# A change to a kernel

A Trainium2 kernel in raw Bass for eight cores. Each change is traced through the code before it is run; then its result is given, and at the end why.

## The inputs

From the reference program:

~~~python
kernel_name = 'mk_perceiver_d1_seqx_r2_5f099f'
~~~

The reference program's inputs, by name, type and shape, before any split over the cores:

~~~text
x: float32 [32, 64, 512]
ctx_512: float32 [32, 512, 256]
L0_xattn_Wq: float32 [512, 512]
L0_xattn_bq: float32 [512]
L0_xattn_Wk: float32 [256, 512]
L0_xattn_bk: float32 [512]
L0_xattn_Wv: float32 [256, 512]
L0_xattn_bv: float32 [512]
L0_attn_Wq: float32 [512, 512]
L0_attn_bq: float32 [512]
L0_attn_gq: float32 [512]
L0_attn_betaq: float32 [512]
L0_attn_Wk: float32 [512, 512]
L0_attn_bk: float32 [512]
L0_attn_gk: float32 [512]
L0_attn_betak: float32 [512]
L0_attn_Wv: float32 [512, 512]
L0_attn_bv: float32 [512]
L0_attn_gv: float32 [512]
L0_attn_betav: float32 [512]
L0_attn_Wfq: float32 [512, 512]
L0_attn_bfq: float32 [512]
L0_attn_Wfk: float32 [512, 512]
L0_attn_bfk: float32 [512]
L0_attn_ga: float32 [512]
L0_attn_ba: float32 [512]
L0_attn_W1: float32 [512, 2048]
L0_attn_b1: float32 [2048]
L0_attn_W2: float32 [2048, 512]
L0_attn_b2: float32 [512]
L0_ffn_gate_w: float32 [512, 8]
L0_ffn_experts: float32 [8, 512, 512]
~~~

## The kernel

This version passes the check below. Parts that the changes do not touch are left out, as marked.

~~~python
import concourse.bass as bass
from concourse import mybir
from contextlib import ExitStack
CORES = 8
B, NQ, D = 32, 64, 512
BC = B // CORES
NK, KD = 512, 256
H, DH = 16, 32
MLP = 2048
E, SLOTS = 8, 8
P = 128
TOK = BC * NQ
T = TOK // P
BPT = P // NQ
DC, CC, KC = D // P, KD // P, NK // P
HC = P // DH
KVW = P + HC
ROWB = BC * HC
LN_EPS, GATE_MIN, DEN_EPS = 1e-5, 1e-6, 1e-6
SINKHORN_ROUNDS = 8
BS = BPT * SLOTS
R = T * E
UNIT = 1024
STAGES, RING = 8, 8
LAG = 3
U_XQ, U_XK, U_XV, U_Q, U_K, U_V, U_FQ, U_FK, U_MLP = 0, 2, 3, 4, 6, 8, 10, 12, 14
MLP_UNITS = MLP // 256
# ... lines 28 to 30 left out
MLP_ORDER = _order
U_W1 = [U_MLP + MLP_ORDER.index(("w1", u)) for u in range(MLP_UNITS)]
U_W2 = [U_MLP + MLP_ORDER.index(("w2", u)) for u in range(MLP_UNITS)]
EARLY = 3
SKEW = 4
U_EXP = U_MLP + 2 * MLP_UNITS
GATHERED = 5
DENSE = E - GATHERED
U_GATHERED = U_EXP + 2 * DENSE
UNITS = U_EXP + 2 * E
ROUTED = GATHERED * BS
WHOLE = 4
PARTED = GATHERED - WHOLE
PIECES = WHOLE // PARTED
WIDTH = D // PIECES
EXPERT_ORDER = [(e, t) for t in range(T) for e in range(DENSE)]
ADD_ORDER = [EXPERT_ORDER.index((e, t)) for e in range(DENSE) for t in range(T)]
CONST_COLS = {}
_at = 0
for _name, _width in [("ident", P), ("block_mask", KVW), ("off_batch", TOK), ("head_of_row", H), ("row_to_feature", P),
                      ("row_is_bc", BC * DC), ("same_batch", P), ("slot_code", P), ("token_id", 1), ("probe_mask", HC),
                      ("ones", P), ("bias_sign", 1), ("bias_low", 1)]:
    CONST_COLS[_name] = (_at, _at + _width)
    _at += _width
CONST_WIDTH = _at
ROWS = ["gq", "betaq", "gk", "betak", "gv", "betav", "ga", "ba"]
BIASES = ["x_bv", "bq", "bk", "bv", "bfk", "b2"]
COLS = ["x_bq", "x_bk", "bfq", "bfk"]
COL_WIDTH = len(COLS) * DC + MLP // P + DC * E
QUADS = 4
POOL_UNITS = {0, 2, 3, 4, 5, 6, 8, 9, 10, 11, 12, 17, 18, 19} | {u for u in range(20, U_EXP) if u % 3 == 2}
BORROWED = (U_EXP, U_EXP + 1)
NATIVE = frozenset(U_W1[:EARLY])
LOADED = list(range(U_FQ)) + [U_FK, U_FK + 1, U_FQ, U_FQ + 1] + list(range(U_MLP, U_GATHERED))
SPLIT = [u for u in LOADED if u not in NATIVE]
RINGED = [u for u in SPLIT if u not in BORROWED]
FINISHED = list(range(U_FQ)) + [U_FQ, U_FQ + 1, U_FK, U_FK + 1] + list(range(U_MLP, U_GATHERED))
def slot_of(u):
    return RINGED.index(u) % RING
def freed_by(u):
    if u in BORROWED:
        return U_FK + 1
    n = RINGED.index(u)
    return RINGED[n - RING] if n >= RING else -1
def finished(u):
    return FINISHED.index(u) + 1
def splittable(done):
    if done < U_W1[EARLY]:
        return max(STAGES + done, STAGES + U_FK + 1)
    return max(u for u in range(U_GATHERED) if all(freed_by(v) <= done for v in SPLIT if v <= u))
def split_upto(u):
    return SPLIT[:SPLIT.index(u) + 1]
def stage_slot(n):
    return n % STAGES
def in_stage(u):
    return stage_slot(SPLIT.index(u))
def second_half(j):
    return stage_slot(len(SPLIT) + j)
def build(nc, d, out):
    fp32 = mybir.dt.float32
    f32r = mybir.dt.float32r
    bf16 = mybir.dt.bfloat16
    u32 = mybir.dt.uint32
    ALU = mybir.AluOpType
    ACT = mybir.ActivationFunctionType
    AX = mybir.AxisListType.X
    PARTS = ((0, 0), (0, 1), (1, 0))
    ctx = ExitStack()
    with ctx:
        def sb(name, shape, dt=fp32):
            return ctx.enter_context(nc.sbuf_tensor(name, shape, dt))
        def sem(name):
            return ctx.enter_context(nc.semaphore(name))
# ... lines 104 to 122 left out
        G_SLOTS = 4
# ... lines 124 to 131 left out
        HALF = BC * NK * CC
        ctxs = area[:, 0:HALF].rearrange("p (b k c) -> p b k c", b=BC, k=KC)
        ctxT = area[:, HALF:2 * HALF].rearrange("p (c b k) -> p c b k", c=CC, b=BC)
        W = T * D
        at = [0]
        def place(width):
            at[0] += width
            return area[:, at[0] - width:at[0]]
# ... lines 140 to 146 left out
        DENSE_PRODUCTS = DENSE * T
        KEPT = DENSE_PRODUCTS - 4
# ... lines 149 to 176 left out
        lneg = sb("lneg", [P, T, 2])
        lsm = sb("lsm", [P, T, 4])
        s0in = sb("s0in", [P, T, BPT * DC])
        den = sb("den", [P, T, DC, HC])
        gates = sb("gates", [P, R])
        top_v = sb("top_v", [P, BPT, SLOTS])
        top_i = sb("top_i", [P, BPT, SLOTS], u32)
        top_f = sb("top_f", [P, BS])
        best = sb("best", [P, 2, T])
        spare = probs[:, :, :].rearrange("p t k -> p (t k)")
        chosen = spare[:, 0:T * ROUTED].rearrange("p (t r) -> p t r", t=T)
        won = spare[:, T * ROUTED:T * ROUTED + 2 * T * P].rearrange("p (g t r) -> p g t r", g=2, t=T)
        raw_T = xn.rearrange("p t (c q) -> p t c q", c=DC)
        spare_T = pT[:, :, :, :].rearrange("p t k q -> p (t k q)")
        routed = (spare_T[:, 0:D], spare_T[:, D:D + WIDTH])
        def native(u):
            return (g32.rearrange("p s f q -> p (s f q)"), spare, spare_T)[U_W1.index(u)]
        def half(u, w):
            if u in BORROWED:
                return (qT, kT)[u - U_EXP][:, w].rearrange("p c q -> p (c q)")
            return ring[:, slot_of(u), w, :]
        gate_of = sb("gate_of", [P, R])
        NORMS = ["x", "x1", "q", "k", "v", "o", "y"]
        bn = {n: sb("bn_" + n, [P, T, 6]) for n in NORMS}
        mv = {n: sb("mv_" + n, [P, T, 2]) for n in NORMS}
        var_eps = {n: sb("var_eps_" + n, [P, T]) for n in NORMS}
        rstd = {n: sb("rstd_" + n, [P, T]) for n in NORMS}
        banks = ctx.enter_context(nc.psum_tensor("banks", [P, 8, 512], fp32))
        col_inv = banks[:, 1, 2 * R:3 * R]
        row_sum = banks[:, 1, 3 * R:3 * R + T]
        XT_BANKS = {"x": (2, 3), "x1": (2, 3), "o": (6, 4), "y": (6, 7)}
        XT_NTH = {"x": 0, "x1": 1, "o": 2, "y": 3}
        GATE_BANK = 0
        RAW_BANK = 1
        S0_BANKS = (3, 5)
        XQ_BANKS, XK_BANKS = (0, 1, 6, 7), slice(0, 2)
        Q_BANKS, K_BANKS, V_BANKS = (0, 4), (1, 5), (6, 2)
        QT_BANKS, KT_BANKS = (7, 3), (0, 4)
        LOGIT_BANKS, FK_BANKS = QT_BANKS, K_BANKS
        FQ_BANKS = (5, 4)
        KV_PAIRS = ((0, 6), (2, 4))
        ND_PAIRS = (0, 2)
        ON_BANKS = (7, 5)
        H1_BANKS = (0, 1, 7, 5)
        EXPERT_BANKS = (4, 5, 6, 7)
        GATHER_BANKS, ROUTED_BANKS, WON_BANK = (0, 2), (3, 0), 1
        SCATTERS = [(0, 0, PIECES), (1, 0, PIECES // 2), (1, PIECES // 2, PIECES)]
        def piece(n):
            return slice(n * WIDTH, (n + 1) * WIDTH)
        def scattered(t, a, b):
            return banks[:, t * PIECES + a:t * PIECES + b, 0:WIDTH]
        def bank(k):
            return banks[:, k, :]
        def two_banks(k):
            return banks[:, k:k + 2, 0:2 * KVW].rearrange("p a (k w) -> p a k w", k=2)
        def split(ap, n):
            return ap.rearrange("p (a b) -> p a b", a=n)
        def bc(ap, n, shape):
            return ap.unsqueeze(n).broadcast_to(shape)
        def chunks(ap):
            return split(ap, 2)
        def logits_of(t):
            b = bank(LOGIT_BANKS[t])
            return b[:, 0:P], b[:, P:P + 1]
        def scores_of(t):
            b = bank(LOGIT_BANKS[t])
            return b[:, 2 * P:2 * P + H], b[:, 3 * P:3 * P + BPT * DC]
        def q_bank(f):
            return bank(XQ_BANKS[f])[:, 0:TOK]
        def tile_cols(t):
            return slice(t * P, (t + 1) * P)
        in_x = [sem(f"in_x{t}") for t in range(T)]
        in_ident, in_const, in_cols, in_rows, in_bias = (
            sem(n) for n in ("in_ident", "in_const", "in_cols", "in_rows", "in_bias"))
# ... lines 251 to 255 left out
        unit_mm = sem("unit_mm")
# ... lines 257 to 274 left out
        ones_set, zero_done = sem("ones_set"), sem("zero_done")
        tanh_0, tanh_q, pq_ready = sem("tanh_0"), sem("tanh_q"), sem("pq_ready")
        tanh_k, pk_ready = sem("tanh_k"), sem("pk_ready")
        pm_ready, lg_mm, lm_ready, exp_ready = sem("pm_ready"), sem("lg_mm"), sem("lm_ready"), sem("exp_ready")
# ... lines 279 to 290 left out
        def wait_low(eng, u):
            on_pool = u in POOL_UNITS
            eng.wait_ge(lo_pool if on_pool else lo_dve, len([v for v in split_upto(u) if (v in POOL_UNITS) == on_pool]))
        def wait_high(eng, u):
            eng.wait_ge(hi_split, len(split_upto(u)))
        def wait_unit(eng, u):
            if u in NATIVE:
                eng.wait_ge(in_native, 16 * (U_W1.index(u) + 1))
            else:
                eng.wait_ge(in_unit[in_stage(u)], 16 * (SPLIT.index(u) // STAGES + 1))
        NTH = {"x_v": 1, "q": 2, "k": 3, "v": 4, "fk": 5, "w2": 6, "experts": 7}
        LAST_UNIT = {"x_v": U_XV, "q": U_Q + 1, "k": U_K + 1, "v": U_V + 1, "fk": U_FK + 1, "w2": U_EXP - 1}
        def wait_tile(eng, n, t):
            if t == 0:
                eng.wait_ge(tile0_mm, NTH[n])
            else:
                eng.wait_ge(unit_mm, finished(LAST_UNIT[n]))
        def whole(i, j):
            if i == 0:
                return rows[:, 2 * j:2 * j + 2, :] if j < WHOLE else held[:, j - WHOLE]
            return split(stage[:, second_half(j), :], 2)
        def wait_expert(eng, e, t):
            if t == 0:
                eng.wait_ge(tile0_mm, NTH["experts"] + e)
            else:
                eng.wait_ge(unit_mm, U_EXP + 2 * (e + 1))
        def low(eng, u):
            wait_high(eng, u)
            return eng.tensor_tensor(half(u, 1), stage[:, in_stage(u), :], half(u, 0).bitcast(fp32), ALU.subtract)
        block = ctx.enter_context(nc.Block())
        @block.sync
        def _(sp):
            def unit(u):
                if u in NATIVE:
                    if u == U_W1[0]:
                        sp.wait_ge(pT_mm, T)
                        sp.wait_ge(pv_mm, T)
                    sp.dma_start(native(u), d["weights"][u]).then_inc(in_native, 16)
                else:
                    n = SPLIT.index(u)
                    if n >= STAGES:
                        wait_low(sp, SPLIT[n - STAGES])
                    sp.dma_start(stage[:, in_stage(u), :], d["weights"][u]).then_inc(in_unit[in_stage(u)], 16)
# ... lines 334 to 357 left out
            for j in range(GATHERED):
                sp.dma_start(whole(0, j), d["weights"][U_GATHERED + j].rearrange("p (k f) -> p k f", k=2))\
                    .then_inc(in_gathered[0], 16)
            for j in range(GATHERED):
                wait_low(sp, SPLIT[len(SPLIT) + j - STAGES])
                sp.dma_start(whole(1, j), d["weights"][U_GATHERED + GATHERED + j].rearrange("p (k f) -> p k f", k=2))\
                    .then_inc(in_gathered[1], 16)
            for n, (t, a, b) in enumerate(SCATTERS):
# ... lines 366 to 370 left out
        def _(pool):
            count = [0]
            def edge(ins):
                ins.then_inc(pool_chain, 1)
                count[0] += 1
                return count[0]
            def rsqrt(n, t):
                pool.wait_ge(mv_ready[n], t + 1)
                v = edge(pool.tensor_scalar(var_eps[n][:, t:t + 1], mv[n][:, t, 1:2], LN_EPS, None, ALU.add))
                pool.wait_ge(pool_chain, v)
                pool.tensor_tensor(rstd[n][:, t:t + 1], var_eps[n][:, t:t + 1], minus_half[:, :], ALU.pow)\
                    .then_inc(rstd_ready[n], 1)
            done = [0]
            def lows(upto):
                for u in split_upto(upto)[done[0]:]:
                    if u in POOL_UNITS:
                        low(pool, u).then_inc(lo_pool, 1)
                done[0] = len(split_upto(upto))
            def add_norm(t):
                pool.wait_ge(norm_ready["x1"], t + 1)
                pool.tensor_tensor(res[:, t, :], res[:, t, :], xn[:, t, :], ALU.add).then_inc(xn_added[t], 1)
            v = edge(pool.memset(minus_half[:, :], -0.5))
# ... lines 393 to 396 left out
            lows(4)
            rsqrt("x1", 0)
            lows(6)
            rsqrt("x1", 1)
            pool.wait_ge(pv_mm, T)
            pool.memset(sv[:, :, :, P:KVW], 1.0).then_inc(ones_set, 1)
            def residual(t):
                pool.wait_ge(norm_ready["o"], t + 1)
                pool.wait_ge(xn_added[t], 1)
                pool.tensor_tensor(res[:, t, :], res[:, t, :], on[:, t, :], ALU.add).then_inc(res_ready, 1)
# ... lines 407 to 424 left out
            residual(1)
            pool.wait_ge(unit_mm, finished(U_W1[EARLY - 1]))
            pool.memset(won, 0.0).then_inc(won_zeroed, 1)
            lows(U_EXP - 1)
# ... lines 429 to 431 left out
        def _(act):
            done = [0]
            def highs(upto):
                upto = split_upto(min(upto, U_GATHERED - 1))
                for u in upto[done[0]:]:
                    wait_unit(act, u)
                    if freed_by(u) >= 0:
                        act.wait_ge(unit_mm, finished(freed_by(u)))
                    act.copy(half(u, 0), stage[:, in_stage(u), :]).then_inc(hi_split, 1)
                done[0] = max(done[0], len(upto))
            def high_halves(dst, t, bk, mm, nth, ready):
                act.wait_ge(mm, nth)
                for i in range(2):
                    act.copy(dst[:, 0, 2 * i:2 * i + 2, tile_cols(t)], split(bank(bk), DC)[:, 2 * i:2 * i + 2, :])\
                        .then_inc(ready, 1)
            def norm_high(n, t):
                high_halves(xT, t, XT_BANKS[n][t], xT_mm, XT_NTH[n] * T + t + 1, xT_hi)
            highs(0)
            norm_high("x", 0)
# ... lines 451 to 463 left out
            def cross_probs(t):
                act.wait_ge(abias_ready, t + 1)
                act.activation(probs[:, t, :], bank(6 + t), ACT.Exp, bias=abias[:, t:t + 1],
                               accum_out=lsum[:, t:t + 1]).then_inc(probs_ready, 1)
            def probs_copy(t):
                act.wait_ge(pT_mm, t + 1)
                act.copy(pT[:, t], split(bank(2 + t), KC)).then_inc(pT_ready, 1)
            def attended_copy(t):
                act.wait_ge(pv_mm, t + 1)
                act.wait_ge(rl_ready, t + 1)
                act.activation(o32[:, t, :], bank(t)[:, 0:KD], ACT.Copy, scale=rl[:, t:t + 1]).then_inc(o_ready, 1)
            def attended_high(t):
                act.wait_ge(oT_mm, t + 1)
                act.copy(oT[:, 0, :, tile_cols(t)], split(bank(2 + t)[:, 0:CC * P], CC)).then_inc(oT_hi, 1)
# ... lines 478 to 492 left out
            attended_high(1)
            norm_high("x1", 0)
            highs(8)
            norm_high("x1", 1)
            highs(9)
            def queries_high(t):
                high_halves(qT, t, QT_BANKS[t], QT_mm, t + 1, QT_hi)
            def keys_high(t):
                high_halves(kT, t, KT_BANKS[t], KT_mm, t + 1, KT_hi)
            def probe_exp(t):
                act.wait_ge(lm_ready, t + 1)
                lw, s0_exp = logits_of(t)
                act.activation(lw, lw, ACT.Exp, bias=lneg[:, t, 1:2], accum_out=lsm[:, t, 0:1])
                act.activation(s0_exp, lneg[:, t, 1:2], ACT.Exp).then_inc(exp_ready, 1)
            def key_features(t):
                wait_tile(act, "fk", t)
                act.activation(pk[:, t, :], bank(FK_BANKS[t]), ACT.Tanh).then_inc(tanh_k, 1)
            def query_features(u):
                act.wait_ge(unit_mm, finished(U_FQ + u))
                halves = chunks(bank(FQ_BANKS[u]))
                for o in range(2):
                    f = 2 * u + o
                    ins = act.activation(halves[:, o, :], halves[:, o, :], ACT.Tanh, bias=col["bfq"][:, f:f + 1])
                ins.then_inc(tanh_q, 1)
                act.wait_ge(tanh_q, u + 1)
                act.activation(pqT[:, 2 * u:2 * u + 2, :], halves, ACT.Identity, bias=1.0).then_inc(pq_ready, 1)
            def second_blocks(t):
                act.wait_ge(kv_mm, t + 1)
                for h in range(HC):
                    act.activation(kv[:, t * BPT + 1, :, h * DH:(h + 1) * DH].rearrange("p (a k) w -> p a k w", a=2),
                                   two_banks(KV_PAIRS[t][1])[:, :, :, h * DH:(h + 1) * DH], ACT.Copy,
                                   scale=c["block_mask"][:, P + h:P + h + 1]).then_inc(kv_block, 1)
            def attended_T(t):
                act.wait_ge(xn_added[t], 1)
                act.wait_ge(xT_mm, XT_NTH["o"] * T + t + 1)
                act.copy(raw_T[:, t], split(bank(XT_BANKS["o"][t]), DC)).then_inc(a32_ready, 1)
            queries_high(0)
            highs(12)
            keys_high(0)
            highs(13)
            queries_high(1)
            highs(11)
            probe_exp(0)
            key_features(0)
            keys_high(1)
            highs(U_W1[3])
            query_features(0)
            second_blocks(0)
            probe_exp(1)
            highs(U_W1[3] + 1)
            query_features(1)
            highs(U_W1[3] + 2)
            key_features(1)
            attended_T(0)
            second_blocks(1)
            norm_high("o", 0)
            highs(U_W1[3] + 4)
            attended_T(1)
            norm_high("o", 1)
            highs(STAGES + U_FK + 1)
            for u in range(MLP_UNITS):
                act.wait_ge(unit_mm, finished(U_W1[u]))
                if u >= 2:
                    act.wait_ge(g_ready, u - 1)
                for o in range(2):
                    f = 2 * u + o
                    ins = act.activation(g32[:, u % 2, o, :], bank(H1_BANKS[u % 4])[:, o * TOK:(o + 1) * TOK], ACT.Gelu,
                                         bias=b1c[:, f:f + 1])
                ins.then_inc(g_raw, 1)
                highs(splittable(U_W1[u] - (u < EARLY)))
            def raw_copy(t):
                act.wait_ge(raw_mm, t + 1)
                act.copy(raw_T[:, t], split(bank(RAW_BANK), DC)).then_inc(raw_ready, 1)
            raw_copy(0)
            highs(U_GATHERED - 1)
            norm_high("y", 0)
            raw_copy(1)
            norm_high("y", 1)
            def keep(n):
                e, t = EXPERT_ORDER[n]
                wait_expert(act, e, t)
                act.copy(kept[:, n, :], bank(EXPERT_BANKS[n % len(EXPERT_BANKS)])).then_inc(kept_ready, 1)
            for n in range(KEPT):
                keep(n)
            for h, b in enumerate(GATHER_BANKS):
# ... lines 578 to 585 left out
        def _(dve):
            count = [0]
            def edge(ins):
                ins.then_inc(dve_chain, 1)
                count[0] += 1
                return count[0]
            def after(v):
                dve.wait_ge(dve_chain, v)
            done = [0]
            def lows(upto):
                upto = split_upto(min(upto, U_GATHERED - 1))
                for u in upto[done[0]:]:
                    if u not in POOL_UNITS:
                        low(dve, u).then_inc(lo_dve, 1)
                done[0] = max(done[0], len(upto))
            def stats(n, t, ap):
                after(edge(dve.bn_stats(bn[n][:, t, :], ap)))
                dve.bn_aggr(mv[n][:, t, :], bn[n][:, t, :]).then_inc(mv_ready[n], 1)
            def norm(n, t, out_, in_):
                dve.wait_ge(rstd_ready[n], t + 1)
                dve.tensor_scalar(out_, in_, mv[n][:, t, 0:1], rstd[n][:, t:t + 1], ALU.subtract, ALU.mult)\
                    .then_inc(norm_ready[n], 1)
            def like(vector, ap):
                return split(vector, DC) if len(ap.shape) == 3 else vector
            def centre(n, t, out_, in_, gain):
                dve.wait_ge(mv_ready[n], t + 1)
                return edge(dve.scalar_tensor_tensor(out_, in_, mv[n][:, t, 0:1], like(row[gain], in_), ALU.subtract, ALU.mult))
            def scale(n, t, out_, in_, shift, centred):
                after(centred)
                dve.wait_ge(rstd_ready[n], t + 1)
                dve.scalar_tensor_tensor(out_, in_, rstd[n][:, t:t + 1], like(row[shift], in_), ALU.mult, ALU.add)\
                    .then_inc(norm_ready[n], 1)
            def low_halves(dst, t, bk, hi, nth, ready):
                dve.wait_ge(hi, 2 * nth + 2)
                for i in range(2):
                    dve.tensor_tensor(dst[:, 1, 2 * i:2 * i + 2, tile_cols(t)], split(bank(bk), DC)[:, 2 * i:2 * i + 2, :],
                                      dst[:, 0, 2 * i:2 * i + 2, tile_cols(t)].bitcast(fp32), ALU.subtract)\
                        .then_inc(ready, 1)
            def norm_low(n, t):
                low_halves(xT, t, XT_BANKS[n][t], xT_hi, XT_NTH[n] * T + t, xT_lo)
            dve.memset(idle[:, :], 0.0).then_inc(idle_ready, 1)
            for t in range(T):
# ... lines 628 to 655 left out
            dve.wait_ge(tanh_0, 1)
            after(edge(dve.tensor_scalar(phi0[:, :], phi0[:, :], 1.0, None, ALU.add)))
            zk_done = edge(dve.tensor_tensor(zero_key[:, :, :], bc(phi0[:, :], 2, [P, DC, HC]),
                                             bc(c["block_mask"][:, P:KVW], 1, [P, DC, HC]), ALU.mult))
            def attended_low(t):
                dve.wait_ge(oT_hi, t + 1)
                dve.tensor_tensor(oT[:, 1, :, tile_cols(t)], split(bank(2 + t)[:, 0:CC * P], CC),
                                  oT[:, 0, :, tile_cols(t)].bitcast(fp32), ALU.subtract).then_inc(oT_lo, 1)
# ... lines 664 to 670 left out
            wait_tile(dve, "x_v", 0)
            stats("x1", 0, bank(4))
            norm("x1", 0, xn[:, 0, :], bank(4))
            attended_low(1)
            dve.wait_ge(norm_ready["x1"], 1)
            dve.tensor_tensor(res[:, 0, :], bank(4), xn[:, 0, :], ALU.add).then_inc(xn_added[0], 1)
            norm_low("x1", 0)
            wait_tile(dve, "x_v", 1)
            dve.tensor_tensor(res[:, 1, :], bank(5), res[:, 1, :], ALU.add).then_inc(x1_ready, 1)
            dve.wait_ge(x1_ready, 1)
            stats("x1", 1, res[:, 1, :])
            norm("x1", 1, xn[:, 1, :], res[:, 1, :])
            lows(7)
            PROJ_BANKS = {"q": Q_BANKS, "k": K_BANKS, "v": V_BANKS}
            def project(n, t):
                wait_tile(dve, n, t)
                stats(n, t, bank(PROJ_BANKS[n][t]))
            def queries(t):
                b = bank(Q_BANKS[t])
                scale("q", t, qn[:, t, :], b, "betaq", centre("q", t, b, b, "gq"))
            def keys(t):
                b = bank(K_BANKS[t])
                scale("k", t, kn[:, t, :], b, "betak", centre("k", t, b, b, "gk"))
            def values(t):
                b = split(bank(V_BANKS[t]), DC)
                scale("v", t, sv[:, t, :, 0:P], b, "betav", centre("v", t, b, b, "gv"))
            def queries_low(t):
                low_halves(qT, t, QT_BANKS[t], QT_hi, t, QT_lo)
            def keys_low(t):
                low_halves(kT, t, KT_BANKS[t], KT_hi, t, KT_lo)
            def probes(t):
                pairs = slice(t * BPT, (t + 1) * BPT)
                dve.wait_ge(QT_mm, t + 1)
                v = edge(dve.tensor_reduce(probe[:, :, pairs], bank(QT_BANKS[t]).rearrange("p (c b q) -> p c b q", c=DC, b=BPT),
                                           AX, ALU.add))
                dve.wait_ge(zeroed, 1)
                after(v)
                dve.tensor_tensor(pm[:, t, :, t * BPT * HC:(t + 1) * BPT * HC].rearrange("p c (b h) -> p c b h", b=BPT),
                                  bc(probe[:, :, pairs], 3, [P, DC, BPT, HC]),
                                  c["probe_mask"].unsqueeze(1).unsqueeze(1).broadcast_to([P, DC, BPT, HC]), ALU.mult)\
                    .then_inc(pm_ready, 1)
            def probe_max(t):
                lw, _ = logits_of(t)
                dve.wait_ge(lg_mm, t + 1)
                after(edge(dve.tensor_tensor(lw, lw, c["off_batch"][:, tile_cols(t)], ALU.add)))
                after(edge(dve.tensor_reduce(lneg[:, t, 0:1], lw, AX, ALU.max)))
                dve.tensor_scalar(lneg[:, t, 1:2], lneg[:, t, 0:1], 0.0, -1.0, ALU.max, ALU.mult).then_inc(lm_ready, 1)
            def probe_scores(t):
                lw, s0_exp = logits_of(t)
                dve.wait_ge(exp_ready, t + 1)
                after(edge(dve.tensor_tensor(lsm[:, t, 2:3], lsm[:, t, 0:1], s0_exp, ALU.add)))
                after(edge(dve.reciprocal(lsm[:, t, 3:4], lsm[:, t, 2:3])))
                dve.tensor_scalar(lm[:, tile_cols(t)], lw, lsm[:, t, 3:4], None, ALU.mult)
                mine = slice(t * BPT * DC, (t + 1) * BPT * DC)
                dve.scalar_tensor_tensor(s0in[:, t, :], s0_exp.broadcast_to([P, BPT * DC]), lsm[:, t, 3:4],
                                         c["row_is_bc"][:, mine], ALU.mult, ALU.mult).then_inc(score_ready, 1)
            def weighted_keys(t):
                score, by_batch = scores_of(t)
                dve.wait_ge(ex_mm, t + 1)
                after(zk_done)
                s0_done = edge(dve.tensor_tensor(
                    s0kv[:, t * BPT:(t + 1) * BPT], bc(by_batch.rearrange("p (b c) -> p b c", b=BPT), 3, [P, BPT, DC, HC]),
                    zero_key[:, :, :].unsqueeze(1).broadcast_to([P, BPT, DC, HC]), ALU.mult))
                dve.wait_ge(tanh_k, t + 1)
                by_head = pk[:, t, :].rearrange("p (h e) -> p h e", h=H)
                dve.scalar_tensor_tensor(by_head, by_head, 1.0, bc(score, 2, [P, H, DH]), ALU.add, ALU.mult).then_inc(pk_ready, 1)
                return s0_done
            def blocks(t, s0_done):
                dve.wait_ge(kv_mm, t + 1)
                after(s0_done)
                for bt in range(BPT):
                    first = 0 if bt == 0 else P
                    if bt == 1:
                        dve.wait_ge(kv_block, HC * (t + 1))
                    found = two_banks(KV_PAIRS[t][bt])
                    sums = found[:, :, :, P:KVW]
                    after(edge(dve.tensor_tensor(sums, sums, s0kv[:, t * BPT + bt].rearrange("p (a k) h -> p a k h", a=2), ALU.add)))
                    dve.tensor_tensor(
                        kv[:, t * BPT + bt, :, first:KVW].rearrange("p (a k) w -> p a k w", a=2), found[:, :, :, first:KVW],
                        c["block_mask"][:, first:KVW].unsqueeze(1).unsqueeze(1).broadcast_to([P, 2, 2, KVW - first]), ALU.mult)\
                        .then_inc(kv_ready, 1)
            def products(t):
                return two_banks(ND_PAIRS[t])
            def inverses(t):
                dve.wait_ge(nd_mm, t + 1)
                after(edge(dve.tensor_scalar(den[:, t, :, :].rearrange("p (a k) h -> p a k h", a=2),
                                             products(t)[:, :, :, P:KVW], DEN_EPS, None, ALU.add)))
                return edge(dve.reciprocal(den[:, t, :, :], den[:, t, :, :]))
            def attended(t):
                after(inverses(t))
                for a in range(2):
                    v = edge(dve.tensor_tensor(
                        bank(ON_BANKS[t])[:, a * 256:(a + 1) * 256].rearrange("p (k h e) -> p k h e", k=2, h=HC),
                        products(t)[:, a, :, 0:P].rearrange("p k (h e) -> p k h e", h=HC),
                        bc(den[:, t, 2 * a:2 * a + 2, :], 3, [P, 2, HC, DH]), ALU.mult))
                after(v)
                stats("o", t, bank(ON_BANKS[t]))
            def attended_norm(t):
                b = bank(ON_BANKS[t])
                scale("o", t, on[:, t, :], b, "ba", centre("o", t, b, b, "ga"))
            project("q", 0)
            dve.wait_ge(in_rows, 16)
            norm_low("x1", 1)
            queries(0)
            project("k", 0)
            keys(0)
            project("q", 1)
            queries_low(0)
            probes(0)
            queries(1)
            keys_low(0)
            project("k", 1)
            lows(13)
            keys(1)
            probe_max(0)
            queries_low(1)
            project("v", 0)
            probe_scores(0)
            keys_low(1)
            values(0)
            s0_done = weighted_keys(0)
            probes(1)
            project("v", 1)
            values(1)
            probe_max(1)
            blocks(0, s0_done)
            probe_scores(1)
            attended(0)
            s0_done = weighted_keys(1)
            attended_norm(0)
            blocks(1, s0_done)
            norm_low("o", 0)
            attended(1)
            attended_norm(1)
            norm_low("o", 1)
            lows(STAGES + U_FK + 1)
            for u in range(MLP_UNITS):
                dve.wait_ge(g_raw, u + 1)
                if u >= G_SLOTS:
                    dve.wait_ge(unit_mm, U_W2[u - G_SLOTS] + 1)
                after(edge(dve.tensor_copy(gT[:, u % G_SLOTS, 0], g32[:, u % 2])))
                dve.tensor_tensor(gT[:, u % G_SLOTS, 1], g32[:, u % 2], gT[:, u % G_SLOTS, 0].bitcast(fp32), ALU.subtract)\
                    .then_inc(g_ready, 1)
                lows(splittable(U_W1[u] - (u < EARLY)))
            def x2(t):
                wait_tile(dve, "w2", t)
                dve.wait_ge(res_ready, t + 1)
                dve.tensor_tensor(res[:, t, :], bank(2 + t), res[:, t, :], ALU.add).then_inc(x2_ready, 1)
                dve.wait_ge(x2_ready, t + 1)
                stats("y", t, res[:, t, :])
            def y_norm(t):
                norm("y", t, y[:, t, :], res[:, t, :])
            def gate_mean(t):
                dve.wait_ge(rstd_ready["y"], t + 1)
                dve.tensor_scalar(mean_part[:, t, :], gate_sum[:, :], mv["y"][:, t, 0:1], rstd["y"][:, t:t + 1], ALU.mult, ALU.mult)\
                    .then_inc(mean_ready, 1)
            def gate_values(t):
                dve.wait_ge(mean_ready, t + 1)
                dve.wait_ge(gl_mm, t + 1)
                return edge(dve.scalar_tensor_tensor(gates[:, t * E:(t + 1) * E], bank(GATE_BANK)[:, t * E:(t + 1) * E],
                                                     rstd["y"][:, t:t + 1], mean_part[:, t, :], ALU.mult, ALU.subtract))
            dve.wait_ge(gs_mm, 1)
            after(edge(dve.tensor_copy(gate_sum[:, :], bank(GATE_BANK)[:, T * E:(T + 1) * E])))
            x2(0)
            y_norm(0)
            gate_mean(0)
            lows(U_GATHERED - 2)
            gate_values(0)
            lows(U_GATHERED - 1)
            norm_low("y", 0)
            x2(1)
            gate_mean(1)
            after(gate_values(1))
            dve.tensor_scalar(gates[:, :], gates[:, :], GATE_MIN, None, ALU.max).then_inc(gates_ready, 1)
            y_norm(1)
            for r in range(SINKHORN_ROUNDS):
# ... lines 847 to 863 left out
            for b in range(BPT):
                v = edge(dve.tensor_scalar(top_f[0:R, b * SLOTS:(b + 1) * SLOTS], top_i[0:R, b, :], float(b * NQ), None, ALU.add))
            after(v)
            dve.tensor_tensor(split(picks[0:R], R), bc(top_f[0:R, :], 1, [R, R, BS]), bc(c["ident"][0:R, 0:R], 2, [R, R, BS]),
                              ALU.mult).then_inc(picks_ready, 1)
            dve.wait_ge(picks_mm, 1)
            slots = split(bank(1)[:, 0:T * P], T)
            dve.tensor_scalar(chosen, slots[:, :, DENSE * BS:E * BS], c["token_id"], None, ALU.is_equal).then_inc(chosen_ready, 1)
            after(edge(dve.scalar_tensor_tensor(wcode, slots, c["token_id"], bc(c["slot_code"], 1, [P, T, P]),
                                                ALU.is_equal, ALU.mult)))
            after(edge(dve.tensor_reduce(best[:, 0, :], wcode, AX, ALU.max)))
            after(edge(dve.tensor_scalar(best[:, 1, :], best[:, 0, :], 0.5, None, ALU.max)))
            after(edge(dve.tensor_tensor(wcode, wcode, bc(best[:, 1, :], 2, [P, T, P]), ALU.is_equal)))
            dve.wait_ge(won_zeroed, 1)
# ... lines 878 to 890 left out
            for i, n in enumerate(ADD_ORDER):
                e, t = EXPERT_ORDER[n]
                if n < KEPT:
                    dve.wait_ge(kept_ready, n + 1)
                    product = kept[:, n, :]
                else:
                    wait_expert(dve, e, t)
                    product = bank(EXPERT_BANKS[n % len(EXPERT_BANKS)])
# ... lines 899 to 909 left out
        def _(pe):
            ident = c["ident"]
            def keep_clock(n, bk=7):
                for _ in range(n):
                    pe.matmul(bank(bk), idle[:, 0:P], idle[:, :], start=True, stop=True)
            def transposes(bk, in_, n):
                for k in range(n):
                    ins = pe.transpose(bank(bk)[:, k * P:(k + 1) * P], in_(k), ident)
                return ins
            BY_OUTPUT = [(o, part, k) for o in range(2) for part in PARTS for k in range(DC)]
            BY_PART = [(o, part, k) for part in PARTS for o in range(2) for k in range(DC)]
            BY_INPUT = [(o, part, 2 * i + k) for i in range(2) for o in range(2) for part in PARTS for k in range(2)]
            def chunks_of(bk):
                return [bank(bk)[:, o * TOK:(o + 1) * TOK] for o in range(2)]
            def stationary(u, outs, x, ready=lambda l, k: None, order=BY_OUTPUT):
                wait_high(pe, u)
                met, done = set(), [0, 0]
# ... lines 927 to 938 left out
            def add_bias(out_, n, first=True):
                i = BIASES.index(n)
                at, q = i // QUADS * D, i % QUADS * DH
                pe.wait_ge(bias_ready, i // QUADS + 1)
                pe.matmul(out_, ones_r[q:q + 2, :], bias[q:q + 2, at:at + D], start=first, stop=False)
            def moving(u, out_, x, first=False, last=True, between=lambda k: None, ready=lambda l: None):
                wait_high(pe, u)
                for n, (w, l) in enumerate(PARTS):
                    if w == 0:
                        ready(l)
                    else:
                        wait_low(pe, u)
                    for k in range(2):
                        ins = pe.matmul(out_, x(l, k), half(u, w)[:, k * D:(k + 1) * D],
                                        start=(first and k == 0 and n == 0), stop=(last and k == 1 and n == len(PARTS) - 1))
                        between(2 * n + k)
                return ins
            def projection(u, t, bks, xT_, bias_=None, ready=lambda l, i: None, between=lambda: None, within=lambda k: None):
                if bias_ is not None:
                    add_bias(bank(bks[t]), bias_)
                for i in range(2):
                    ins = moving(u + i, bank(bks[t]), lambda l, k: xT_[:, l, 2 * i + k, tile_cols(t)], last=(i == 1),
                                 ready=lambda l: ready(l, i), between=lambda k: within(6 * i + k))
                    if t == T - 1:
                        ins.then_inc(unit_mm, 1)
                    if i == 0:
                        between()
                if t == 0:
                    ins.then_inc(tile0_mm, 1)
            def norm_transposes(n, t, bk, src, mm):
                pe.wait_ge(norm_ready[n], t + 1)
                transposes(bk, lambda k: src[:, t, k * P:(k + 1) * P], DC).then_inc(mm, 1)
            def x_transposes(n, t, src):
                norm_transposes(n, t, XT_BANKS[n][t], src, xT_mm)
            def half_ready(n, t, i, l=1):
                pe.wait_ge(xT_lo if l == 1 else xT_hi, 2 * (XT_NTH[n] * T + t) + i + 1)
            def both_ready(n):
                def ready(l, k):
                    if k % 2 == 0:
                        half_ready(n, T - 1, k // 2, l)
                return ready
            pe.wait_ge(idle_ready, 1)
            keep_clock(10)
            pe.wait_ge(in_ident, 16)
            for t in range(T):
                x_transposes("x", t, xn)
            keep_clock(3)
            for u in range(2):
                stationary(U_XQ + u, [q_bank(2 * u + o) for o in range(2)], xT, both_ready("x") if u == 0 else lambda l, k: None,
                           BY_PART if u == 0 else BY_OUTPUT)
            def by_key_bias(chunks):
                for t in range(T):
                    for k in chunks:
                        for l in range(2):
                            ins = pe.matmul(bank(S0_BANKS[t])[:, 0:2], qT[:, l, k, tile_cols(t)], bk_pair[:, k, :],
                                            start=(k == 0 and l == 0), stop=(k == DC - 1 and l == 1))
                return ins
            pe.wait_ge(vec_pairs, 1)
            pe.wait_ge(qT_lo, 2)
            by_key_bias(range(2))
            stationary(U_XK, [banks[:, XK_BANKS][:, o, 0:TOK] for o in range(2)], qT, lambda l, k: pe.wait_ge((qT_hi, qT_lo)[l], k + 1), BY_INPUT)
            by_key_bias(range(2, DC)).then_inc(s0_mm, 1)
            pe.wait_ge(in_ctxT, 16)
# ... lines 1002 to 1009 left out
            def probs_transposes(t):
                pe.wait_ge(probs_ready, t + 1)
                transposes(2 + t, lambda k: probs[:, t, k * P:(k + 1) * P], KC).then_inc(pT_mm, 1)
            def probs_context(t, chunks=range(KC)):
                pe.wait_ge(in_ctx[t], 16)
                pe.wait_ge(pT_ready, t + 1)
                for k in chunks:
                    for bt in range(BPT):
                        ins = pe.matmul(bank(t)[bt * NQ:(bt + 1) * NQ, 0:KD], pT[:, t, k, bt * NQ:(bt + 1) * NQ],
                                        ctxs[:, t * BPT + bt, k, :], start=(k == 0), stop=(k == KC - 1))
                if k == KC - 1:
                    ins.then_inc(pv_mm, 1)
            def attended_transposes(t):
                pe.wait_ge(o_ready, t + 1)
                transposes(2 + t, lambda k: o32[:, t, k * P:(k + 1) * P], CC).then_inc(oT_mm, 1)
            def attended_values(t):
                moving(U_XV, bank(4 + t), lambda l, k: oT[:, l, k, tile_cols(t)],
                       ready=lambda l: pe.wait_ge((oT_hi, oT_lo)[l], t + 1))\
                    .then_inc(unit_mm if t == T - 1 else tile0_mm, 1)
            probs_transposes(0)
            pe.matmul(bank(4), ident, res[:, 0, :], start=True, stop=False)
# ... lines 1031 to 1041 left out
            add_bias(bank(V_BANKS[0]), "bv")
            x_transposes("x1", 0, xn)
            attended_values(1)
            pe.wait_ge(xn_added[0], 1)
            add_bias(bank(Q_BANKS[1]), "bq")
            def query_transposes(t):
                norm_transposes("q", t, QT_BANKS[t], qn, QT_mm)
            def key_transposes(t):
                norm_transposes("k", t, KT_BANKS[t], kn, KT_mm)
            def probe_logits(t):
                pe.wait_ge(pm_ready, t + 1)
                pe.wait_ge(KT_lo, 2 * (t + 1))
                lw, _ = logits_of(t)
                for l in range(2):
                    for k in range(DC):
                        ins = pe.matmul(lw[k * DH:(k + 1) * DH, :], pm[:, t, k, :], kT[:, l, k, tile_cols(t)].bitcast(fp32),
                                        start=(l == 0), stop=(l == 1))
                ins.then_inc(lg_mm, 1)
            def token_scores(t):
                pe.wait_ge(score_ready, t + 1)
                score, by_batch = scores_of(t)
                pe.matmul(score, lm[:, tile_cols(t)], c["head_of_row"], start=True, stop=True)
                pe.matmul(by_batch, c["row_to_feature"], s0in[:, t, :], start=True, stop=True).then_inc(ex_mm, 1)
            def key_features(t, within=lambda k: None):
                if t == 1:
                    pe.wait_ge(pq_ready, 1)
                projection(U_FK, t, FK_BANKS, kT, "bfk", ready=lambda l, i: pe.wait_ge((KT_hi, KT_lo)[l], 2 * t + i + 1),
                           within=within)
            def query_features(u):
                if u == 1:
                    pe.wait_ge(KT_lo, 2 * T)
                stationary(U_FQ + u, chunks_of(FQ_BANKS[u]), qT, lambda l, k: pe.wait_ge((QT_hi, QT_lo)[l], 2 + k // 2 + 1))
            def keys_by_values(t):
                pe.wait_ge(ones_set, 1)
                pe.wait_ge(norm_ready["v"], t + 1)
                pe.wait_ge(pk_ready, t + 1)
                if t == 1:
                    pe.wait_ge(pq_ready, 2)
                for k in range(DC):
                    for bt in range(BPT):
                        ins = pe.matmul(bank(KV_PAIRS[t][bt] + k // 2)[:, (k % 2) * KVW:(k % 2 + 1) * KVW],
                                        pk[bt * NQ:(bt + 1) * NQ, t, k * P:(k + 1) * P], sv[bt * NQ:(bt + 1) * NQ, t, k, :],
                                        start=True, stop=True)
                ins.then_inc(kv_mm, 1)
            def by_queries(t):
                pe.wait_ge(pq_ready, 2)
                pe.wait_ge(kv_ready, BPT * (t + 1))
                pe.wait_ge(kv_block, HC * (t + 1))
                for k in range(DC):
                    for bt in range(BPT):
                        b = t * BPT + bt
                        ins = pe.matmul(bank(ND_PAIRS[t] + k // 2)[bt * NQ:(bt + 1) * NQ, (k % 2) * KVW:(k % 2 + 1) * KVW],
                                        pqT[:, k, b * NQ:(b + 1) * NQ], kv[:, b, k, :], start=True, stop=True)
                ins.then_inc(nd_mm, 1)
            def early_up(u, t):
                wait_unit(pe, U_W1[u])
                pe.wait_ge(a32_ready, t + 1)
                for o in range(2):
                    for k in range(DC):
                        at = k * 256 + o * P
                        ins = pe.matmul(bank(H1_BANKS[u])[:, o * TOK + t * P:o * TOK + (t + 1) * P],
                                        native(U_W1[u])[:, at:at + P], raw_T[:, t, k, :],
                                        start=(k == 0), stop=(k == DC - 1))
                if t == T - 1:
                    ins.then_inc(unit_mm, 1)
            projection(U_Q, 0, Q_BANKS, xT, ready=lambda l, i: half_ready("x1", 0, i, l))
            add_bias(bank(V_BANKS[1]), "bv")
            projection(U_K, 0, K_BANKS, xT, between=lambda: x_transposes("x1", 1, xn))
            projection(U_Q, 1, Q_BANKS, xT, ready=lambda l, i: half_ready("x1", 1, i, l))
            query_transposes(0)
            projection(U_K, 1, K_BANKS, xT, "bk")
            key_transposes(0)
            projection(U_V, 0, V_BANKS, xT)
            query_transposes(1)
            probe_logits(0)
            key_features(0)
            key_transposes(1)
            projection(U_V, 1, V_BANKS, xT)
            token_scores(0)
            query_features(0)
            keys_by_values(0)
            probe_logits(1)
            query_features(1)
            token_scores(1)
            key_features(1, within=lambda k: by_queries(0) if k == 2 else None)
            keep_clock(4, 6)
            keys_by_values(1)
            x_transposes("o", 0, on)
            early_up(0, 0)
            by_queries(1)
            for u in range(1, EARLY):
                early_up(u, 0)
            pe.wait_ge(mv_ready["o"], T)
            add_bias(bank(2), "b2")
            x_transposes("o", 1, on)
            add_bias(bank(3), "b2")
            for u in range(EARLY):
                early_up(u, 1)
            def down(u, t, between=lambda k: None):
                last = u == MLP_UNITS - 1
                ins = moving(U_W2[u], bank(2 + t), lambda l, k: gT[:, u % G_SLOTS, l, k, tile_cols(t)], last=last, between=between)
                if t == T - 1:
                    ins.then_inc(unit_mm, 1)
                elif last:
                    ins.then_inc(tile0_mm, 1)
            for what, u in MLP_ORDER[EARLY:-SKEW]:
                if what == "w1":
                    if u >= 4:
                        pe.wait_ge(g_raw, u - 3)
                    stationary(U_W1[u], chunks_of(H1_BANKS[u % 4]), xT,
                               lambda l, k: half_ready("o", T - 1, k // 2, l) if k % 2 == 0 else None)
                else:
                    pe.wait_ge(g_ready, u + 1)
                    for t in range(T):
                        down(u, t)
            def raw_transposes(t):
                pe.wait_ge(x2_ready, t + 1)
                transposes(RAW_BANK, lambda k: res[:, t, k * P:(k + 1) * P], DC).then_inc(raw_mm, 1)
            def gate_logits(t):
                pe.wait_ge(raw_ready, t + 1)
                for k in range(DC):
                    ins = pe.matmul(bank(GATE_BANK)[:, t * E:(t + 1) * E], raw_T[:, t, k, :], gw[:, k, :],
                                    start=(k == 0), stop=(k == DC - 1))
                ins.then_inc(gl_mm, 1)
# ... lines 1166 to 1178 left out
            FIRST_ROUND, PER_ROUND = 14, 6
            LAST_ROUND = FIRST_ROUND + PER_ROUND * (SINKHORN_ROUNDS - 1)
            def routing(n):
# ... lines 1182 to 1188 left out
                if rest == 0 and 0 <= r < SINKHORN_ROUNDS:
                    if r == 0:
                        pe.wait_ge(gates_ready, 1)
                    else:
                        pe.wait_ge(sink_done, r)
                    pe.matmul(bank(1)[:, 0:R], c["same_batch"], gates[:, :], start=True, stop=True).then_inc(cs_mm, 1)
# ... lines 1195 to 1200 left out
            def dense(n, i):
                e, t = EXPERT_ORDER[n]
                if i == 0 and n >= len(EXPERT_BANKS):
                    pe.wait_ge(kept_ready, n - len(EXPERT_BANKS) + 1)
                ins = moving(U_EXP + 2 * e + i, bank(EXPERT_BANKS[n % len(EXPERT_BANKS)]),
                             lambda l, k: xT[:, l, 2 * i + k, tile_cols(t)],
                             first=(i == 0), last=(i == 1), between=lambda k: routing(12 * n + 6 * i + k),
                             ready=lambda l: half_ready("y", t, i, l))
                if t == T - 1:
                    ins.then_inc(unit_mm, 1)
                elif i == 1:
                    ins.then_inc(tile0_mm, 1)
# ... lines 1213 to 1224 left out
            S = T * BS
            def slots_of(j, k):
                return routedT[:, k, j * S:(j + 1) * S]
# ... lines 1228 to 1235 left out
            pe.wait_ge(won_ready, 2 * T)
            transposes(WON_BANK, lambda n: won[:, n // T, n % T, :], 2 * T).then_inc(won_mm, 1)
            for i in range(2):
                for k in range(2):
# ... lines 1240 to 1248 left out
            def from_whole(t, pieces):
                for n in pieces:
                    pe.matmul(scattered(t, n, n + 1)[:, 0, :], wonT[:, 0, t, :], routed[0][:, piece(n)], start=True, stop=False)
            def from_parted(t):
                for n in range(PIECES):
                    mine = slice(n * P // PIECES, (n + 1) * P // PIECES)
                    ins = pe.matmul(scattered(t, n, n + 1)[:, 0, :], wonT[mine, 1, t, :], routed[1][mine, :], start=False, stop=True)
                ins.then_inc(scatter_mm, 1)
# ... lines 1257 to 1263 left out
def constants():
# ... lines 1265 to 1267 left out
    def put(name, value):
        a, b = CONST_COLS[name]
        cc[:, a:b] = value
    heads = p[:, None] // DH == np.arange(HC)[None, :]
    chunk, rest = p // DH, p % DH
    b, hd, real = rest // HC % BC, rest % HC, rest < ROWB
    put("ident", np.eye(P))
    put("block_mask", np.concatenate([p[:, None] // DH == p[None, :] // DH, heads], 1))
    put("off_batch", np.where(b[:, None] == np.arange(TOK)[None, :] // NQ, 0.0, -1e30))
    put("head_of_row", real[:, None] & ((chunk * HC + hd)[:, None] == np.arange(H)[None, :]))
    put("row_to_feature", real[:, None] & (hd[:, None] == p[None, :] // DH))
    put("row_is_bc", real[:, None] & ((b * DC + chunk)[:, None] == np.arange(BC * DC)[None, :]))
    put("same_batch", p[:, None] // NQ == p[None, :] // NQ)
    put("bias_sign", np.where(p % DH == 0, 1.0, np.where(p % DH == 1, -1.0, 0.0))[:, None])
    put("bias_low", (p % DH == 1)[:, None])
    put("slot_code", (p % SLOTS * E + p // BS + 1)[None, :])
    put("token_id", p[:, None])
    put("probe_mask", heads / (NQ * DH ** 0.5))
    put("ones", 1.0)
    return cc
def kernel(**inputs):
# ... lines 1289 to 1293 left out
    def stationary(w):
        return [w[:, j:j + 256].reshape(4, P, 256).transpose(1, 0, 2).reshape(P, UNIT) for j in range(0, w.shape[1], 256)]
    def moving(w):
        return [w[j:j + 256].reshape(2, P, 512).transpose(1, 0, 2).reshape(P, UNIT) for j in range(0, w.shape[0], 256)]
# ... lines 1298 to 1306 left out
    def by_feature(v):
        return v.reshape(-1, P).T
    def vector(n):
        return a["L0_xattn_" + n[2:]] if n.startswith("x_") else a["L0_attn_" + n]
# ... lines 1311 to 1319 left out
    for core in range(CORES):
# ... lines 1321 to 1327 left out
    d = {n[3:]: nc.dram_tensor(n, v.shape, _mybir.dt.from_np(v.dtype), kind="ExternalInput").ap()
         for n, v in maps[0].items()}
    out = nc.dram_tensor("out", (T, P, D), _mybir.dt.float32, kind="ExternalOutput").ap()
# ... lines 1331 to 1334 left out
~~~

## The check

Each version is built for the chip and then run in the instruction-level simulator with its race detector on. The run must end, and the outputs must be finite and agree with the reference within bounds. A version can fail by a data race, a semaphore race, a deadlock, NaN or inf, wrong values, a read of memory that it has not written, or a refusal by the build. The simulator fills memory that was never written with NaN and refuses most reads of bytes that still belong to an earlier tile. The race detector takes semaphore waits and drains, with what follows from them, as order. Queue order serves between TensorE's matmuls and transposes, except in the row-tile case below; on another engine it does not order a compute instruction's write after an earlier compute instruction's read, whatever the distance. It also counts as data races, when nothing orders them, two engines on one PSUM bank and 32-partition quadrant, reads included; two matmuls from different row tiles of one tiling mode into one bank and quadrant; and two Pool instructions in which different Q7 cores both read or both write the same 16 partitions, the cores being counted from each operand's start partition. A wait on an engine's compute instruction covers its earlier compute instructions. Most reads of SBUF or PSUM bytes last written under another tensor's name are refused, padding included.

## Change 1, to the kernel above

~~~diff
--- before.py
+++ after.py
@@ -64,7 +64,7 @@
 LOADED = list(range(U_FQ)) + [U_FK, U_FK + 1, U_FQ, U_FQ + 1] + list(range(U_MLP, U_GATHERED))
 SPLIT = [u for u in LOADED if u not in NATIVE]
 RINGED = [u for u in SPLIT if u not in BORROWED]
-FINISHED = list(range(U_FQ)) + [U_FQ, U_FQ + 1, U_FK, U_FK + 1] + list(range(U_MLP, U_GATHERED))
+FINISHED = list(range(U_FQ)) + [U_FQ, U_FK, U_FK + 1, U_FQ + 1] + list(range(U_MLP, U_GATHERED))
 def slot_of(u):
     return RINGED.index(u) % RING
 def freed_by(u):
@@ -204,7 +204,7 @@
         banks = ctx.enter_context(nc.psum_tensor("banks", [P, 8, 512], fp32))
         col_inv = banks[:, 1, 2 * R:3 * R]
         row_sum = banks[:, 1, 3 * R:3 * R + T]
-        XT_BANKS = {"x": (2, 3), "x1": (2, 3), "o": (6, 4), "y": (6, 7)}
+        XT_BANKS = {"x": (2, 3), "x1": (2, 3), "o": (4, 6), "y": (6, 7)}
         XT_NTH = {"x": 0, "x1": 1, "o": 2, "y": 3}
         GATE_BANK = 0
         RAW_BANK = 1
@@ -214,10 +214,10 @@
         QT_BANKS, KT_BANKS = (7, 3), (0, 4)
         LOGIT_BANKS, FK_BANKS = QT_BANKS, K_BANKS
         FQ_BANKS = (5, 4)
-        KV_PAIRS = ((0, 6), (2, 4))
+        KV_PAIRS = ((0, 6), (2, 6))
         ND_PAIRS = (0, 2)
-        ON_BANKS = (7, 5)
-        H1_BANKS = (0, 1, 7, 5)
+        ON_BANKS = (5, 7)
+        H1_BANKS = (0, 1, 5, 7)
         EXPERT_BANKS = (4, 5, 6, 7)
         GATHER_BANKS, ROUTED_BANKS, WON_BANK = (0, 2), (3, 0), 1
         SCATTERS = [(0, 0, PIECES), (1, 0, PIECES // 2), (1, PIECES // 2, PIECES)]
@@ -540,11 +540,11 @@
             second_blocks(0)
             probe_exp(1)
             highs(U_W1[3] + 1)
+            key_features(1)
             query_features(1)
+            second_blocks(1)
             highs(U_W1[3] + 2)
-            key_features(1)
             attended_T(0)
-            second_blocks(1)
             norm_high("o", 0)
             highs(U_W1[3] + 4)
             attended_T(1)
@@ -795,12 +795,12 @@
             probe_max(1)
             blocks(0, s0_done)
             probe_scores(1)
+            s0_done = weighted_keys(1)
             attended(0)
-            s0_done = weighted_keys(1)
+            blocks(1, s0_done)
             attended_norm(0)
-            blocks(1, s0_done)
+            attended(1)
             norm_low("o", 0)
-            attended(1)
             attended_norm(1)
             norm_low("o", 1)
             lows(STAGES + U_FK + 1)
@@ -1075,8 +1075,6 @@
                 pe.wait_ge(ones_set, 1)
                 pe.wait_ge(norm_ready["v"], t + 1)
                 pe.wait_ge(pk_ready, t + 1)
-                if t == 1:
-                    pe.wait_ge(pq_ready, 2)
                 for k in range(DC):
                     for bt in range(BPT):
                         ins = pe.matmul(bank(KV_PAIRS[t][bt] + k // 2)[:, (k % 2) * KVW:(k % 2 + 1) * KVW],
@@ -1121,15 +1119,15 @@
             query_features(0)
             keys_by_values(0)
             probe_logits(1)
+            key_features(1)
+            token_scores(1)
             query_features(1)
-            token_scores(1)
-            key_features(1, within=lambda k: by_queries(0) if k == 2 else None)
-            keep_clock(4, 6)
             keys_by_values(1)
+            by_queries(0)
+            keep_clock(4, 4)
+            by_queries(1)
             x_transposes("o", 0, on)
-            early_up(0, 0)
-            by_queries(1)
-            for u in range(1, EARLY):
+            for u in range(EARLY):
                 early_up(u, 0)
             pe.wait_ge(mv_ready["o"], T)
             add_bias(bank(2), "b2")
~~~

### Trace

1. The hunks in order.
 - FINISHED becomes ..., U_FQ, U_FK, U_FK+1, U_FQ+1: it maps units to `unit_mm` counts.
 - XT_BANKS["o"] goes (6,4) to (4,6).
 - KV_PAIRS[1] goes (2,4) to (2,6); ON_BANKS (7,5) to (5,7); H1_BANKS (0,1,7,5) to (0,1,5,7).
 - ACT: `key_features(1)` moves before `query_features(1)`, and `second_blocks(1)` before `highs(U_W1[3] + 2)`.
 - DVE order is now `weighted_keys(1)`, `attended(0)`, `blocks(1)`, `attended_norm(0)`, `attended(1)`, `norm_low("o", 0)`, `attended_norm(1)`.
 - PE: `keys_by_values(1)` loses its `pq_ready` 2 wait. The order is now `key_features(1)`, `token_scores(1)`, `query_features(1)`, `keys_by_values(1)`, `by_queries(0)`, `keep_clock(4, 4)`, `by_queries(1)`, transposes of "o" 0, then the three early_up.

2. Does FINISHED match the PE? Units 0..9 give counts 1..10. PE then runs `query_features(0)` (unit 10, count 11), `key_features(1)` (`if t == T - 1: ins.then_inc(unit_mm, 1)` twice, units 12 and 13, counts 12 and 13), and `query_features(1)` (unit 11, count 14). The list gives 11, 12, 13, 14. The increment inside `stationary` is left out; one per unit is what the tables before and after both assume. ACT waits 11 for FQ 0, 13 for fk tile 1 and 14 for FQ 1, each its own producer.

3. `freed_by` returns U_FK + 1 for the borrowed units 30 and 31, whose halves are qT and kT. Count 13 no longer covers `query_features(1)`, which reads qT. Can ACT overwrite qT early? `highs(STAGES + U_FK + 1)` stops at 21. Unit 30 is reached only in the MLP loop, after `act.wait_ge(unit_mm, finished(U_W1[u]))`; those counts exceed 14. The weak number is covered by an earlier wait on the same engine.

4. Ring reuse: RINGED indices 10..13 hold 12, 13, 10, 11, so (with units 14 to 16 native) units 21, 22, 23, 24 wait for 12, 13, 10, 11, that is counts 12, 13, 11, 14. Each is the last read of its slot. `highs(21)` needs 12, which PE reaches long before.

5. Bank 5 in PE `key_features(1)`: FQ 0 used it, and ACT rewrites it in place. `if t == 1: pe.wait_ge(pq_ready, 1)` stands before the bias matmul. K tile 1 in bank 5 was released through `norm_ready["k"]` 2 in `key_transposes(1)`. Bank 4 in `query_features(1)`: KT tile 1 is released by `pe.wait_ge(KT_lo, 2 * T)`.

6. `keys_by_values(1)` writes banks 2, 3, 6, 7. Banks 6 and 7 still hold tile 0's bt=1 products, read by ACT `second_blocks(0)` and by DVE `blocks(0)`. Is that ordered without the removed wait? PE waits for `pk_ready` 2, made in `weighted_keys(1)`, which follows `blocks(0, s0_done)` on DVE; a wait covers earlier DVE instructions. `blocks(0)` itself waited for `kv_block` 4, covering ACT. Bank 2 (V tile 1) is released by `norm_ready["v"]` 2. Bank 3 (logits and scores of tile 1) was last read by `probe_scores(1)` and `weighted_keys(1)`, and ACT's part by `exp_ready` 2. The old wait guarded banks 4 and 5, no longer written here.

7. Row tiles: pk[0:64] goes to banks 2/3 and pk[64:128] to 6/7, never one bank for both. In 6/7, tile 0 and tile 1 both come from rows 64.

8. `by_queries(0)` writes banks 0 and 1, read by `blocks(0)` bt=0; `kv_ready` 2 covers that. `keep_clock(4, 4)` writes bank 4, where ACT ran FQ 1: `by_queries(0)` has already waited for `pq_ready` 2, whose increment is on the last read. `by_queries(1)` writes banks 2 and 3 after `kv_ready` 4 and `kv_block` 8.

9. DVE `attended(0)` writes bank 5. The last user is ACT's tanh of fk tile 1; `weighted_keys(1)` waited for `tanh_k` 2, and ACT had waited for count 13. `attended(1)` writes bank 7, read by ACT `second_blocks(1)` (`kv_block` 8 waited in `blocks(1)`) and by `blocks(1)` itself. Queue order does not settle that DVE write after a DVE read. However `inverses(1)` waits `nd_mm` 2, PE posted it after `kv_ready` 4, and `kv_ready` 4 sits on the last read.

10. ACT and DVE together on one bank: the Trainium skill's PSUM page says that two engines collide on one bank and quadrant, reads included. During `second_blocks(1)` ACT reads 6/7 while DVE works on 0, 1, 5 and then 2, 3; 6/7 is touched only after `kv_block` 8. In bank 4, `low_halves` waits for both xT_hi increments, posted after `attended_T(0)`.

11. Early up: bank 0 and bank 1 held tile 0's products, bank 5 tile 0's attended values. `a32_ready` 1 follows transposes that waited for `norm_ready["o"]` 1, posted by the last read of bank 5 and after `attended(0)`. Tile 1 stays in bank 7, untouched until `stationary(U_W1[3])`, after `x_transposes("o", 1, on)` waited for `norm_ready["o"]` 2. Bank 6 for those transposes was freed by `kv_ready` 4 and `kv_block` 8. `add_bias(bank(2))` still follows `mv_ready["o"]` 2, which covers tile 1's product reads.

12. Cycle search. PE `token_scores(1)` needs `probe_scores(1)`, which needs `blocks(0)`, `kv_mm` 1 and `kv_block` 4: all earlier on PE and ACT. `exp_ready` 2 needs `lg_mm` 2, posted before `key_features(1)`. ACT `key_features(1)` needs count 13 only, so it does not await PE's FQ 1. `keys_by_values(1)` needs `weighted_keys(1)`, which precedes every `nd_mm` wait on DVE. `blocks(1)` needs `kv_mm` 2 and ACT `second_blocks(1)`, whose predecessor needs count 14, issued before `keys_by_values(1)`. `norm_low("o", 0)` needs transposes that need `attended_norm(0)` only.

13. Pool's middle lines are left out. Could a Pool low of unit 19 sit before an rsqrt that `highs(19)` now awaits through `kv_mm` 2? That chain needs v's rstd, but the old `highs(19)` already stood behind `probe_exp(1)`, hence behind `values(1)`. The o rstd is used only after `weighted_keys(1)` and `blocks(1)`. No new cycle arises.

14. Late reuse: MLP units 2 and 6 use bank 5, 3 and 7 bank 7; `g_raw` u-3 guards by u % 4. Unit 7's bank 7 is reused by "y" tile 1 and the experts, after down projections that waited for `g_ready` 8. Lines 1166 to 1178 are left out; whether they fill bank 7 cannot be seen.

15. `s0kv`, `den`, `lsm`, `kv` are indexed by tile or batch, so `weighted_keys(1)` moved ahead overwrites nothing of tile 0. `after(s0_done)` in `blocks(1)` waits on a smaller count than has passed, and stays valid.

16. Weighing: no printed access is left unordered and counts match the new order. The riskiest new access is the reuse of banks 6/7 by `keys_by_values(1)`, closed by `pe.wait_ge(pk_ready, t + 1)` together with the moved `weighted_keys(1)`. The remaining doubt is the hidden PE tail and aliases in unseen allocations. The forecast is a pass.

Verdict before the run: it passes the check (chance of passing: 87 in 100).

### Result

The version passed the check.

## Why change 1 passed

A near version failed with a data race:

~~~text
PsumBankConflict: PSUM bank conflict (core 0): Activation READ(banks) and the earlier PE WRITE(banks) both use PSUM bank 4, partitions 0-31, and nothing orders them: the earlier instruction is PE instruction #368 and engine Activation is only synchronized with PE instructions through #364.
Prior Instruction I-1518 :  PE Matmult out=[dt.float32@banks_set+2180:[[4096, 128], [1, 132]]] in=[dt.float32@area_set+528084:[[8192, 64], [1, 132]], dt.float32@area_set+530144:[[8192, 64], [1, 128]]] start_tensor_calc=True stop_tensor_calc=True tile_size=(64, 128) tile_position=(64, 0) 
[cut]
~~~

From that version to this one:

~~~diff
--- before.py
+++ after.py
@@ -205,5 +205,5 @@
         col_inv = banks[:, 1, 2 * R:3 * R]
         row_sum = banks[:, 1, 3 * R:3 * R + T]
-        XT_BANKS = {"x": (2, 3), "x1": (2, 3), "o": (6, 4), "y": (6, 7)}
+        XT_BANKS = {"x": (2, 3), "x1": (2, 3), "o": (4, 6), "y": (6, 7)}
         XT_NTH = {"x": 0, "x1": 1, "o": 2, "y": 3}
         GATE_BANK = 0
@@ -215,8 +215,8 @@
         LOGIT_BANKS, FK_BANKS = QT_BANKS, K_BANKS
         FQ_BANKS = (5, 4)
-        KV_PAIRS = ((0, 6), (2, 4))
+        KV_PAIRS = ((0, 6), (2, 6))
         ND_PAIRS = (0, 2)
-        ON_BANKS = (7, 5)
-        H1_BANKS = (0, 1, 7, 5)
+        ON_BANKS = (5, 7)
+        H1_BANKS = (0, 1, 5, 7)
         EXPERT_BANKS = (4, 5, 6, 7)
         GATHER_BANKS, ROUTED_BANKS, WON_BANK = (0, 2), (3, 0), 1
@@ -1125,5 +1125,5 @@
             keys_by_values(1)
             by_queries(0)
-            keep_clock(4, 6)
+            keep_clock(4, 4)
             by_queries(1)
             x_transposes("o", 0, on)
~~~

Change 1 deletes `if t == 1:` / `pe.wait_ge(pq_ready, 2)` from `keys_by_values`. ACT works in place on `FQ_BANKS[1]`, bank 4, until `pq_ready` 2. In the old order the deleted wait was a repeat: `by_queries(0)`, inside `key_features(1)`, had already waited for that count. The new order puts `by_queries(0)` after `keys_by_values(1)`, so no earlier PE wait covers ACT's work on bank 4.

The near version drops the wait but keeps `KV_PAIRS = ((0, 6), (2, 4))`. The printed write starts at element 2180 = 4·512 + 132 with `tile_position=(64, 0)`. That is k = 1, bt = 1 of `keys_by_values(1)`, in bank 4. It is the fourth matmul of that call, #368. ACT is synchronized only through #364, the last PE instruction before the call. The cut message does not name the reader, but the code leaves only `query_features(1)`: it reads bank 4 after waiting for count 14, posted just before the call, while `second_blocks(1)` waits for `kv_mm` 2, posted at the call's end. `pk_ready` 2 does not help, because ACT now runs `key_features(1)` first; in the old order `query_features(1)` came before it, so `tanh_k` 2 covered bank 4 too.

Here `KV_PAIRS[1]` is (2, 6). Banks 6 and 7 were last read by ACT's `second_blocks(0)` and DVE's `blocks(0, s0_done)`. Both are covered by `pe.wait_ge(pk_ready, t + 1)`, since `weighted_keys(1)` follows `blocks(0, s0_done)`, which waited for `kv_block` 4. Bank 4 is next written by `keep_clock(4, 4)`, after `by_queries(0)` waits for `pq_ready` 2.

The deciding rule, that two engines on one PSUM bank and quadrant must be ordered, reads included, is stated by the message and by the Trainium skill's PSUM page.

The trace in hindsight. Step 6 decided it, with step 8 for bank 4.

Step 6 is false in "The old wait guarded banks 4 and 5": in the old order it guarded neither by itself, since `by_queries(0)` had already waited for `pq_ready` 2; in the new order, with the old bank map, it would be needed for bank 4 alone. Bank 5 was already covered by `pq_ready` 1 and by `pk_ready` 2 through `tanh_k` 2.

Step 12 is false in "need `attended_norm(0)` only". On the PE those transposes also stand behind `by_queries(1)`, which waits for `kv_ready` 4 and `kv_block` 8. This makes no cycle, since `blocks(1, s0_done)` comes earlier on DVE.

Steps 2, 13 and 14 leaned on left-out lines: the increment in `stationary`, Pool's middle, and the PE tail. The pass settles those doubts for the simulator. On a chip, not run.

To carry over. When a reordering removes a PE wait before a PSUM write, list each bank written under the new bank map and find, for each, the wait that covers its last access, read or write, on every other engine. One changed bank pair can decide whether the removed wait was needed.
